# A change to a kernel

A Trainium2 kernel in raw Bass. Each change is traced through the code before it is run; then its result is given, and at the end why.

## The inputs

From the reference program:

~~~python
kernel_name = 'mk_xattn_ffn_d1_seqx_r4_30ac66'
~~~

The reference program's inputs, by name, type and shape:

~~~text
x: float32 [16, 512, 256]
ctx_1024: float32 [16, 1601, 256]
L0_xattn_Wq: float32 [256, 256]
L0_xattn_bq: float32 [256]
L0_xattn_Wk: float32 [256, 256]
L0_xattn_bk: float32 [256]
L0_xattn_Wv: float32 [256, 256]
L0_xattn_bv: float32 [256]
L0_xattn_Wo: float32 [256, 256]
L0_xattn_bo: float32 [256]
L0_ffn_Wr: float32 [256, 16]
L0_ffn_Wg: float32 [16, 256, 128]
L0_ffn_Wu: float32 [16, 256, 128]
L0_ffn_Wd: float32 [16, 128, 256]
L0_ffn_Sg: float32 [256, 256]
L0_ffn_Su: float32 [256, 256]
L0_ffn_Sd: float32 [256, 256]
~~~

## The kernel

This version passes the check below. Parts that the changes do not touch are left out, as marked.

~~~python
from contextlib import ExitStack
import concourse.bass as bass
from concourse import mybir
P = 128
F32 = mybir.dt.float32
BF16 = mybir.dt.bfloat16
I32 = mybir.dt.int32
U32 = mybir.dt.uint32
ALU = mybir.AluOpType
ACT = mybir.ActivationFunctionType
AX_X = mybir.AxisListType.X
TOP_K = 32
ROUNDS = TOP_K // 8
LN_EPS = 1e-5
GONE = -3.0e38
TPB = 4
class Count:
    def __init__(self):
        self.base, self.n = 0, 0
    def next(self):
        self.n += 1
        return self.now()
    def now(self, back=0):
        return self.base + (self.n - back)
    def at(self, base, n=0):
        self.base, self.n = base, n
def since(v, first):
    return not isinstance(v, int) or v >= first
def live(v, lag, n):
    return not isinstance(v, int) or 0 <= v - lag < n
def xattn_moe_kernel(nc, x, ctx_1024, Wq, bq, Wk, bk, Wv, bv, Wo, bo, Wr, Wg, Wu, Wd, Sg, Su, Sd, out):
    B, T, D = x.shape
    S = ctx_1024.shape[1]
    E, _, F = Wg.shape
    FS = Sg.shape[1]
    DC = D // P
    FC = FS // P
    NT = B * T // P
    SF = S // P
    SR = S - SF * P
    SC = SF + 1
    SCALE = float(D) ** -0.5
    assert T == TPB * P and D == 2 * P and F == P and FS == 2 * P and B % 4 == 0 and B >= 8 and 0 < SR < P
    EROWS = B * T + P
    MT = 2 * NT + E
    RING = 8
    TURN = 2 * RING
    assert MT % TURN == 0
    GROUPS = [list(range(g, min(g + 4, SC))) for g in range(0, SC, 4)]
    NG = len(GROUPS)
    CHUNKS = [(c, min(c + 512, S)) for c in range(0, S, 512)]
    HALF = 2 * 512
    HALVINGS = D.bit_length() - 1
    TK = 2 * ROUNDS
    RK = 19
    PREP_TURNS = DC * NG + 2 * DC
    BATCH_TURNS = TPB * (NG + 1) + PREP_TURNS + DC + 2 + 1
    MEM_TURNS = DC * NG
    MEM_EARLY, MEM_BESIDE, MEM_LATE = (), ((0,), (1,), (2, 3), (4, 5)), (6, 7)
    assert NG == 4 and DC == 2 and TPB == 2 * DC
    def rows(c):
        return P if c < SF else SR
    x_t = x.rearrange("b (j p) d -> p (b j) d", p=P)
    out_t = out.rearrange("b (j p) d -> p (b j) d", p=P)
    with ExitStack() as ctx:
        def sb(name, shape, dt=F32):
            return ctx.enter_context(nc.sbuf_tensor(name, shape, dt))
        def psum(name, shape, dt=F32):
            return ctx.enter_context(nc.psum_tensor(name, shape, dt))
        def sem(name):
            return ctx.enter_context(nc.semaphore(name))
        expert_in = nc.dram_tensor("expert_in", [E * EROWS, D], F32, kind="Internal").ap()
        expert_out = nc.dram_tensor("expert_out", [MT * P, D], F32, kind="Internal").ap()
        res = sb("res", [P, NT, D])
# ... lines 75 to 82 left out
        xn2 = sb("xn2", [P, 2, TPB, D])
# ... lines 84 to 96 left out
        meanvar2 = sb("meanvar2", [P, TPB, 2])
        rstd2 = sb("rstd2", [P, TPB])
# ... lines 99 to 103 left out
        before = sb("before", [P, P])
# ... lines 105 to 136 left out
        def weight(buf, i, w):
            return buf[:, i, w * DC * D:(w + 1) * DC * D].rearrange("p (c n) -> p c n", c=DC)
# ... lines 139 to 147 left out
        SETUP_COPIES = 7
        NWEIGHTS = 16 * 3
        PADS_PLANNED = 3
        TILES_PLANNED = PADS_PLANNED + 3 + 2 * 4 + 9
        PLAN = TILES_PLANNED + 8
# ... lines 153 to 155 left out
        def reuse(of, n):
            at[0] += n
            assert at[0] <= of.shape[1]
            return of[:, at[0] - n:at[0]]
# ... lines 160 to 209 left out
        s_turnread = sem("turn_read")
# ... lines 211 to 222 left out
        s_ln2 = sem("ln2_stats")
        s_ln2p = sem("ln2_rstd")
        s_xn2 = sem("xn2_ready")
# ... lines 226 to 230 left out
        s_scat = [sem(f"rows_scattered{i}") for i in range(2)]
        s_held = {k: sem(f"held_{k}") for k in ("pool", "dve", "pe")}
# ... lines 233 to 261 left out
        PAIR = 2 * TPB
        NP = B // 2
        def walk(eng, step, turn=None):
            for t in range(PAIR):
                step(t, t // TPB, t % TPB, t // TPB % 2)
# ... lines 267 to 279 left out
        def ewalk(eng, step):
            for i in range(TURN):
                step(i, i)
            with eng.Fori(1, MT // TURN) as p:
                for r in range(TURN):
                    step(p * TURN + r, r)
            for i in range(MT, MT + 6):
                step(i, i % TURN)
        def swalk(eng, step):
            step(0, 0)
            with eng.Fori(0, (B - 4) // 4) as p:
                for i in range(4):
                    step(p * 4 + (i + 1), (i + 1) % 2)
            for b in range(B - 3, B + 1):
                step(b, b % 2)
        def zero_pads(eng, half):
            eng.wait_ge(s_zero, 1)
            eng.wait_ge(s_plan, PADS_PLANNED)
            for e0 in range(half * E // 2, (half + 1) * E // 2, 4):
                firsts = [eng.value_load(pad_row[0:1, e:e + 1], min_val=0, max_val=(E - 1) * EROWS + B * T)
                          for e in range(e0, e0 + 4)]
                for row in firsts:
                    eng.dma_start(expert_in[bass.ds(row, P), :], zero_rows).then_inc(s_pad[half], 16)
        @block.sync
        def _(sp):
            def load_x(b):
                sp.dma_start(res[:, bass.ds(b * TPB, TPB), :], x_t[:, bass.ds(b * TPB, TPB), :]).then_inc(s_x, 16)
            def load_mem(b, par):
                src = ctx_1024[bass.ds(b, 1), :, :]
                sp.dma_start(mem[:, par, 0:SF, 0:D],
                             src[:, 0:SF * P, :].rearrange("a (c p) d -> p (a c) d", p=P)).then_inc(s_mem[par], 16)
                sp.dma_start(mem[0:SR, par, SF, 0:D],
                             src[:, SF * P:S, :].rearrange("a p d -> p (a d)")).then_inc(s_mem[par], 16)
# ... lines 313 to 325 left out
            def load_gate_up(c, done):
                for w, src in enumerate((Wg, Wu)):
                    for e in range(0, E, E // 2):
                        sp.dma_start(Wgu_sb[c][:, e:e + E // 2, w * F:(w + 1) * F],
                                     src[e:e + E // 2, c * P:(c + 1) * P, :].rearrange("e p f -> p e f")).then_inc(done, 16)
# ... lines 331 to 343 left out
            for q in range(2):
                sp.wait_ge(s_scat[q], NP * TPB * 2 * 16 + 16)
            for half in range(2):
                sp.wait_ge(s_pad[half], E // 2 * 16)
            sp.wait_ge(s_plan, TILES_PLANNED)
            def load_rows(i, r):
                row = sp.value_load(tile_row[0:1, bass.ds(i, 1)], min_val=0, max_val=(E - 1) * EROWS + B * T)
                sp.dma_start(xin[:, r, :], expert_in[bass.ds(row, P), :]).then_inc(s_ein[r], 16)
            for i in range(RING):
                load_rows(i, i)
# ... lines 354 to 357 left out
            with sp.Fori(0, NT // TPB) as p:
                sp.wait_ge(s_final, p * (2 * TPB) + 2 * TPB)
                sp.dma_start(out_t[:, bass.ds(p * TPB, TPB), :], res[:, bass.ds(p * TPB, TPB), :]).then_inc(s_out, 16)
            sp.wait_ge(s_out, NT // TPB * 16)
        @block.gpsimd
        def _(pool):
            nc.gpsimd.memset(ident[:], 0.0).then_inc(s_const, 1)
            nc.gpsimd.memset(ones[:], 1.0).then_inc(s_const, 1)
            nc.gpsimd.memset(eps[:], LN_EPS).then_inc(s_const, 1)
            nc.gpsimd.memset(minus_half[:], -0.5).then_inc(s_const, 1)
            nc.gpsimd.memset(zeros[:], 0.0).then_inc(s_const, 1)
            nc.gpsimd.memset(cum[:], 0.0).then_inc(s_const, 1)
            nc.gpsimd.memset(mem[:, :, :, D:D + 1], 1.0).then_inc(s_const, 1)
            nc.gpsimd.iota(iotaE[:], pattern=[[1, E]], base=0, channel_multiplier=0,
                           allow_small_or_imprecise_dtypes=True).then_inc(s_const, 1)
            nc.gpsimd.iota(ebase[:], pattern=[[EROWS, E]], base=0, channel_multiplier=0,
                           allow_small_or_imprecise_dtypes=True).then_inc(s_const, 1)
            for c in range(DC):
                nc.gpsimd.dma_start(Wr_sb[:, c, :], Wr[c * P:(c + 1) * P, :]).then_inc(s_scat[c], 16)
            pool.wait_ge(s_const, 9)
            nc.gpsimd.affine_select(out=ident[:], in_=ident[:], compare_op=ALU.not_equal, fill=1.0, base=0,
                                    pattern=[[-1, P]], channel_multiplier=1).then_inc(s_const, 1)
            nc.gpsimd.affine_select(out=before[:], in_=ones[:], compare_op=ALU.is_ge, fill=0.0, base=-1,
                                    pattern=[[1, P]], channel_multiplier=-1).then_inc(s_const, 1)
            def rstd_of(mv, to, stats_sem, n, done, k):
                pool.wait_ge(stats_sem, n)
                nc.gpsimd.tensor_tensor(to[:], mv[:, :, 1], eps[:], ALU.add).then_inc(done, 1)
                pool.wait_ge(done, k)
                nc.gpsimd.tensor_tensor(to[:], to[:], minus_half[:], ALU.pow).then_inc(done, 1)
            def add_bias(b):
                pool.wait_ge(s_xn, b * TPB + TPB)
                rb = res[:, bass.ds(b * TPB, TPB), :]
                nc.gpsimd.tensor_tensor(rb, rb, out_bias[:, None, :].to_broadcast([P, TPB, D]), ALU.add).then_inc(s_bias, 1)
            def row_constants(b, q):
                pool.wait_ge(s_xnT, b + 1)
                nc.gpsimd.tensor_tensor(xn[:], xn[:], w_row[:, None, :].to_broadcast([P, TPB, D]), ALU.mult).then_inc(s_xnw, 1)
                w, n = D // 2, 1
                while w > 1:
                    pool.wait_ge(s_xnw, b * HALVINGS + n)
                    nc.gpsimd.tensor_tensor(xn[:, :, 0:w], xn[:, :, 0:w], xn[:, :, w:2 * w], ALU.add).then_inc(s_xnw, 1)
                    w, n = w // 2, n + 1
                assert n == HALVINGS
                pool.wait_ge(s_xnw, b * HALVINGS + n)
                if since(b, 2):
                    pool.wait_ge(s_score, b * (2 * TPB) - 2 * TPB)
                nc.gpsimd.tensor_tensor(rowsum[:], xn[:, :, 0], xn[:, :, 1], ALU.add).then_inc(s_rowc, 1)
                pool.wait_ge(s_rowc, b * 2 + 1)
                pool.sem_inc(s_held["pool"], 1)
                nc.gpsimd.tensor_scalar(rowc[:, q, :], rowsum[:], SCALE, rowc0[:, 0:1], ALU.mult, ALU.add).then_inc(s_rowc, 1)
            rstd_of(meanvar, rstd, s_ln, 2 * TPB, s_lnp, 1)
            pool.wait_ge(s_setup_c, SETUP_COPIES)
            add_bias(0)
            row_constants(0, 0)
            def step(t, b, j, par):
                if live(t, 2, NT):
                    pool.wait_ge(s_exp, t * 2 - 2)
                    for a, z in ((0, HALF), (HALF, S)):
                        nc.gpsimd.tensor_tensor(prob[:, a:z], prob[:, a:z], rest[:, j % 2, a:z], ALU.subtract).then_inc(s_masked, 1)
                if isinstance(b, int) and b == B + 1 and j == 0:
                    pool.wait_ge(s_pv, NT)
                    nc.gpsimd.iota(iota_t, pattern=[[1, MT]], base=0, channel_multiplier=0,
                                   allow_small_or_imprecise_dtypes=True).then_inc(s_iota, 1)
                if j == 1 and live(b, -1, B):
                    rstd_of(meanvar, rstd, s_ln, b * 8 + 16, s_lnp, b * 2 + 3)
                if j == 2 and live(b, 2, B):
                    pool.wait_ge(s_route, b * RK - 2 * RK + 15)
                    for n in range(TPB):
                        if n or since(b, 3):
                            pool.wait_ge(s_cum, b * 5 - 10 + n)
                        nc.gpsimd.tensor_tensor(cum[:, n + 1, :], cum[:, n, :], chosen[:, n, :], ALU.add).then_inc(s_cum, 1)
                if j == 2 and live(b, -1, B):
                    add_bias(b + 1)
                if j == 3 and live(b, 1, B):
                    rstd_of(meanvar2, rstd2, s_ln2, b * 8, s_ln2p, b * 3 - 2)
                    mt = bass.ds(b * TPB - TPB, TPB)
                    nc.gpsimd.tensor_tensor(norm2[:, mt, 0], meanvar2[:, :, 0], zeros[:], ALU.add)
                    pool.wait_ge(s_ln2p, b * 3 - 1)
                    nc.gpsimd.tensor_tensor(norm2[:, mt, 1], rstd2[:], zeros[:], ALU.add).then_inc(s_ln2p, 1)
                if j == 3 and live(b, -1, B):
                    row_constants(b + 1, (par + 1) % 2)
                if j == 3 and live(b, 2, B):
                    pool.wait_ge(s_cum, b * 5 - 10 + TPB)
                    pool.wait_ge(s_rankc, b - 1)
                    pool.sem_inc(s_held["pool"], 1)
                    nc.gpsimd.tensor_copy(cum[:, 0, :], cum[:, TPB, :]).then_inc(s_cum, 1)
                    pool.wait_ge(s_route, b * RK - RK)
                    pool.sem_inc(s_held["pool"], 1)
                    for n in range(TPB):
                        for k in range(2):
                            nc.gpsimd.indirect_dma_start(
                                out=expert_in[:, :], out_offset=bass.IndirectOffsetOnAxis(ap=slot_i[:, par, n, k:k + 1], axis=0),
                                in_=xn2[:, par, n, :], in_offset=None).then_inc(s_scat[par], 16)
            walk(pool, step)
            for r in range(RING):
                pool.wait_ge(s_ystore[r], MT // RING * 16)
            with pool.Fori(0, NT // (2 * TPB)) as p:
                for h in range(2):
                    pool.wait_ge(s_gidx, p * 2 + h + 1)
                    pool.sem_inc(s_held["pool"], 1)
                    for r in range(TPB):
                        for k in range(2):
                            nc.gpsimd.indirect_dma_start(
                                out=gath[:, h * TPB + r, k, :], out_offset=None, in_=expert_out[:, :],
                                in_offset=bass.IndirectOffsetOnAxis(ap=gidx[:, h, r, k:k + 1], axis=0)).then_inc(s_gath[h * TPB + r], 16)
        @block.scalar
        def _(act):
            turn = Count()
            def take():
                act.wait_ge(s_turn, turn.next())
                return turnP[(turn.n - 1) % 2]
            def signal(to):
                act.wait_ge(s_turnread, turn.now())
                act.sem_inc(to, 1)
            act.wait_ge(s_bcol, 1)
            nc.scalar.activation(bcols[:].rearrange("p n c -> p (n c)"), outP[:, 0:3 * DC], ACT.Copy).then_inc(s_bcol, 1)
            act.wait_ge(s_setup_p, 1)
            nc.scalar.activation(WoT_sb, turnP[0][:].rearrange("p (c n) -> p c n", c=DC), ACT.Copy).then_inc(s_setup_c, 1)
            act.wait_ge(s_setup_p, 2)
            nc.scalar.activation(Aqk[:], turnP[1][:].rearrange("p (c n) -> p c n", c=DC), ACT.Copy).then_inc(s_setup_c, 1)
            act.wait_ge(s_setup_p, 3)
            nc.scalar.activation(a_bias[:], pvP[:, 0:DC], ACT.Copy, scale=SCALE).then_inc(s_setup_c, 1)
            nc.scalar.activation(rowc0[:], pvP[:, 16:17], ACT.Copy, scale=SCALE).then_inc(s_setup_c, 1)
            act.wait_ge(s_setup_p, 4)
            nc.scalar.activation(Cvo[:], turnP[0][:].rearrange("p (c n) -> p c n", c=DC), ACT.Copy).then_inc(s_setup_c, 1)
            act.wait_ge(s_setup_p, 5)
            nc.scalar.activation(out_bias[:], outP[:, 0:D], ACT.Copy).then_inc(s_setup_c, 1)
            nc.scalar.activation(w_row[:], outP[:, D:2 * D], ACT.Copy).then_inc(s_setup_c, 1)
            def copy_memT(q, i):
                h, g = i % DC, GROUPS[i // DC]
                w = sum(rows(c) for c in g)
                src = take()
                nc.scalar.activation(memT[:, q, h, g[0] * P:g[0] * P + w], src[:, 0:w], ACT.Copy).then_inc(s_turnread, 1)
            def copy_xnT(c):
                src = take()
                nc.scalar.activation(xnT[:, c, :], src[:], ACT.Copy).then_inc(s_turnread, 1)
                if c == DC - 1:
                    signal(s_xnT)
            def copy_qT(c):
                src = take()
                nc.scalar.activation(qT[:, c, :], src[:], ACT.Identity, scale=SCALE,
                                     bias=a_bias[:, c:c + 1]).then_inc(s_turnread, 1)
            act.wait_ge(s_setup_c, SETUP_COPIES)
            for i in range(MEM_TURNS):
                copy_memT(0, i)
            for c in range(DC):
                copy_xnT(c)
            for c in range(DC):
                copy_qT(c)
            def step(t, b, j, par):
                if live(t, 2, NT):
                    act.wait_ge(s_topk, t * TK - TK)
                    nc.scalar.activation(rest[:, j % 2, :], rest[:, j % 2, :], ACT.Exp, bias=negmax[:, j % 2:j % 2 + 1]).then_inc(s_exp, 1)
                if live(t, 0, NT):
                    if j == 0:
                        act.wait_ge(s_rowc, b * 2 + 2)
                    act.wait_ge(s_scored, t * 2 + 1)
                    if since(t, 2):
                        act.wait_ge(s_topk, t * TK - 2 * TK + 2)
                        act.wait_ge(s_exp, t * 2 - 3)
                    nc.scalar.activation(score[:, j % 2, 0:HALF], scoreP[:, 0:HALF], ACT.Identity,
                                         bias=rowc[:, par, j:j + 1]).then_inc(s_score, 1)
                    act.wait_ge(s_scored, t * 2 + 2)
                    nc.scalar.activation(score[:, j % 2, HALF:S], scoreP[:, HALF:S], ACT.Identity,
                                         bias=rowc[:, par, j:j + 1]).then_inc(s_score, 1)
                if live(t, 3, NT):
                    src = take()
                    if since(t, 4):
                        act.wait_ge(s_proj, t - 3)
                    nc.scalar.activation(attT[:], src[:, 0:D].rearrange("p (c n) -> p c n", c=DC), ACT.Copy).then_inc(s_turnread, 1)
                def beside(i):
                    if j == 0 and live(b, 2, B):
                        src = take()
                        if i < DC:
                            nc.scalar.activation(xn2T[:, i, :], src[:], ACT.Copy).then_inc(s_turnread, 1)
                        if i == 2:
                            nc.scalar.activation(logitT, src[0:E, :], ACT.Copy).then_inc(s_turnread, 1)
                        if i == 3:
                            nc.scalar.activation(logit[:], src[:, 0:TPB * E].rearrange("p (j e) -> p j e", e=E),
                                                 ACT.Copy).then_inc(s_turnread, 1)
                            signal(s_logit)
                    if j == 2 and i in (1, 2) and live(b, -1, B):
                        copy_xnT(i - 1)
                    if j == 3 and live(b, -1, B):
                        if i < DC:
                            copy_qT(i)
                        for m in MEM_BESIDE[i]:
                            copy_memT((par + 1) % 2, m)
                def copy_probT(g):
                    if live(t, 2, NT):
                        src = take()
                        if g[0] == 0 and since(t, 3):
                            act.wait_ge(s_pv, t - 2)
                        r = rows(g[-1])
                        nc.scalar.activation(probT[0:r, g[0]:g[-1] + 1, :],
                                             src[0:r, 0:len(g) * P].rearrange("p (c n) -> p c n", n=P),
                                             ACT.Copy).then_inc(s_turnread, 1)
                for g in GROUPS[:2]:
                    copy_probT(g)
                for i in range(NG - 1):
                    if i + 2 < NG:
                        copy_probT(GROUPS[i + 2])
                    beside(i)
# ... lines 560 to 563 left out
                if j == 1 and live(b, 2, B):
                    act.wait_ge(s_route, b * RK - 2 * RK + 2)
                    for n in range(TPB):
                        nc.scalar.activation(rexp[:, n, :], logit[:, n, :], ACT.Exp, bias=lneg[:, n:n + 1],
                                             accum_out=rexps[:, n:n + 1]).then_inc(s_rexp, 1)
                beside(NG - 1)
                if live(t, 2, NT):
                    act.wait_ge(s_pv, t - 1)
# ... lines 572 to 575 left out
                if j == 2 and live(b, 2, B):
                    src = take()
                    nc.scalar.activation(rank[:], src[:, 0:TPB * E].rearrange("p (j e) -> p j e", e=E),
                                         ACT.Copy).then_inc(s_turnread, 1)
                    signal(s_rankc)
                if j == 2 and live(b, -1, B):
# ... lines 582 to 592 left out
            def estep(i, r):
# ... lines 594 to 603 left out
                if live(i, 5, MT):
                    q = (r - 5) % RING
                    act.wait_ge(s_y, i - 4)
                    act.dma_start(expert_out[bass.ds(i * P - 5 * P, P), :], yout[:, q % (RING // 2), :]).then_inc(s_ystore[q], 16)
                if live(i, 4, MT):
                    q = (r - 4) % RING
# ... lines 610 to 616 left out
            def copy_xn3T(b, q):
                for c in range(DC):
                    act.wait_ge(s_turn3, b * DC + c + 1)
                    if c == 0 and since(b, 2):
                        act.wait_ge(s_sgu, b * 2 - 2)
                    nc.scalar.activation(xn3T[:, q, c, :], turnP[c][:], ACT.Copy).then_inc(s_turn3c, 1)
            def tanh_half(b, h):
                act.wait_ge(s_sgu, b * 2 + h + 1)
                if since(b, 1):
                    act.wait_ge(s_hid, b * 4 + 2 * h - 3)
                nc.scalar.activation(tanh3[:, h, :], sguP[2 * h], ACT.Tanh, scale=0.5).then_inc(s_sact, 1)
            def sstep(b, q):
                if live(b, 0, B):
                    tanh_half(b, 0)
                if live(b, -1, B):
                    copy_xn3T(b + 1, (q + 1) % 2)
                if live(b, 0, B):
                    tanh_half(b, 1)
# ... lines 635 to 637 left out
        def _(dve):
            def stats1(b, half):
                if half == 0:
                    dve.wait_ge(s_x, b * 16 + 16)
                    if since(b, 1):
                        dve.wait_ge(s_xn, b * TPB)
                    dve.sem_inc(s_held["dve"], 1)
                for n in range(2 * half, 2 * half + 2):
                    nc.vector.bn_stats(stats[:, n, :], res[:, b * TPB + n, :]).then_inc(s_ln, 1)
            def meanvar1(b):
                dve.wait_ge(s_ln, b * 8 + TPB)
                dve.sem_inc(s_held["dve"], 1)
                for n in range(TPB):
                    nc.vector.bn_aggr(meanvar[:, n, :], stats[:, n, :]).then_inc(s_ln, 1)
            def normed1(b, half):
                if half == 0:
                    dve.wait_ge(s_lnp, b * 2 + 2)
                    if since(b, 1):
                        dve.wait_ge(s_rowc, b * 2)
                for n in range(2 * half, 2 * half + 2):
                    nc.vector.tensor_scalar(xn[:, n, :], res[:, b * TPB + n, :], meanvar[:, n, 0:1], rstd[:, n:n + 1],
                                            ALU.subtract, ALU.mult).then_inc(s_xn, 1)
            dve.wait_ge(s_const, 11)
            dve.wait_ge(s_bcol, 2)
            for c in range(DC):
                nc.vector.tensor_scalar(bq_wide[:, c, :], ones[:], bcols[:, 0, c:c + 1], None, ALU.mult).then_inc(s_wide, 1)
                nc.vector.tensor_scalar(bk_wide[:, c, :], ones[:], bcols[:, 1, c:c + 1], None, ALU.mult).then_inc(s_wide, 1)
                nc.vector.tensor_scalar(bv_wide[:, c, :], ones[:], bcols[:, 2, c:c + 1], None, ALU.mult).then_inc(s_wide, 1)
            for half in range(2):
                stats1(0, half)
            meanvar1(0)
            for half in range(2):
                normed1(0, half)
            def residual(t, j, b, i):
                q, n2 = (j + 1) % 2, (j + 1) % TPB
                r = res[:, t - 3, :]
                if i == 3:
                    dve.wait_ge(s_att, t - 2)
                    if since(t, 5):
                        dve.wait_ge(s_res, t - 4)
                    nc.vector.reciprocal(rsum[:, q:q + 1], att[:, q, D:D + 1]).then_inc(s_rsum, 1)
                if i == 4:
                    dve.wait_ge(s_rsum, t - 2)
                    dve.wait_ge(s_proj, t - 2)
                    if j == 3:
                        dve.wait_ge(s_bias, b + 1)
                    nc.vector.scalar_tensor_tensor(out=r, in0=outP[:, 0:D], scalar=rsum[:, q:q + 1], in1=r,
                                                   op0=ALU.mult, op1=ALU.add).then_inc(s_res, 1)
                if i == 5:
                    dve.wait_ge(s_res, t - 2)
                    dve.sem_inc(s_held["dve"], 1)
                    nc.vector.bn_stats(stats2[:, n2, :], r).then_inc(s_ln2, 1)
                if i == 6:
                    dve.wait_ge(s_ln2, t * 2 - 5)
                    if j == 3 and live(b, 1, B):
                        dve.wait_ge(s_xn2, b * TPB)
                    dve.sem_inc(s_held["dve"], 1)
                    nc.vector.bn_aggr(meanvar2[:, n2, :], stats2[:, n2, :]).then_inc(s_ln2, 1)
            def normed2(b, pp, half):
                if half == 0:
                    dve.wait_ge(s_ln2p, b * 3 + 3)
                    if since(b, 2):
                        dve.wait_ge(s_scat[pp], (b - pp) * (TPB * 16) + 16)
                for n in range(2 * half, 2 * half + 2):
                    nc.vector.tensor_scalar(xn2[:, pp, n, :], res[:, b * TPB + n, :],
                                            meanvar2[:, n, 0:1], rstd2[:, n:n + 1],
                                            ALU.subtract, ALU.mult).then_inc(s_xn2, 1)
            def route(b, i):
                r0 = b * RK
                mt = bass.ds(b * TPB, TPB)
                if i == 3:
                    dve.wait_ge(s_rexp, b * TPB + TPB)
                    nc.vector.reciprocal(rinv[:], rexps[:]).then_inc(s_route, 1)
                    dve.sem_inc(s_held["dve"], 1)
                    for n in range(TPB):
                        nc.vector.max(rtop[:, n, :], rexp[:, n, :]).then_inc(s_route, 1)
                if i == 4:
                    dve.wait_ge(s_route, r0 + 7)
                    dve.sem_inc(s_held["dve"], 1)
                    for n in range(TPB):
                        nc.vector.max_index(ridx[:, n, :], rtop[:, n, :], rexp[:, n, :]).then_inc(s_route, 1)
                    nc.vector.tensor_tensor(gates[:, mt, :], rtop[:, :, 0:2], rinv[:, :, None].to_broadcast([P, TPB, 2]),
                                            ALU.mult).then_inc(s_route, 1)
                if i == 5:
                    dve.wait_ge(s_route, r0 + 12)
                    nc.vector.tensor_copy(choice[:], ridx[:, :, 0:2]).then_inc(s_route, 1)
                if i == 6:
                    dve.wait_ge(s_route, r0 + 13)
                    nc.vector.tensor_tensor(onehot[:], iotaE[:, None, None, :].to_broadcast([P, TPB, 2, E]),
                                            choice[:, :, :, None].to_broadcast([P, TPB, 2, E]), ALU.is_equal).then_inc(s_route, 1)
                if i == 7:
                    dve.wait_ge(s_route, r0 + 14)
                    if since(b, 1):
                        dve.wait_ge(s_rankc, b)
                    nc.vector.tensor_tensor(chosen[:], onehot[:, :, 0, :], onehot[:, :, 1, :], ALU.add).then_inc(s_route, 1)
            def place(b, par, i):
                r0 = b * RK
                mt = bass.ds(b * TPB, TPB)
                if i == 3:
                    dve.wait_ge(s_rankc, b + 1)
                    nc.vector.tensor_tensor(rank[:], rank[:], ebase[:, None, :].to_broadcast([P, TPB, E]), ALU.add).then_inc(s_route, 1)
                if i == 4:
                    dve.wait_ge(s_route, r0 + 16)
                    nc.vector.tensor_tensor(onehot[:], onehot[:], rank[:, :, None, :].to_broadcast([P, TPB, 2, E]),
                                            ALU.mult).then_inc(s_route, 1)
                if i == 5:
                    dve.wait_ge(s_route, r0 + 17)
                    nc.vector.tensor_reduce(slot[:, mt, :], onehot[:], AX_X, ALU.add).then_inc(s_route, 1)
                if i == 6:
                    dve.wait_ge(s_route, r0 + 18)
                    if since(b, 2):
                        dve.wait_ge(s_scat[par], (b - par) * (TPB * 16) + 16)
                    dve.sem_inc(s_held["dve"], 1)
                    nc.vector.tensor_copy(slot_i[:, par, :, :], slot[:, mt, :]).then_inc(s_route, 1)
            def step(t, b, j, par):
                def beside(i):
                    if j == 3 and live(b, 1, B) and i in (1, 2):
                        normed2(b - 1, (par + 1) % 2, i - 1)
                    if j == 0 and live(b, -1, B):
                        if i < 2:
                            stats1(b + 1, i)
                        if i == 2:
                            meanvar1(b + 1)
                    if j == 1 and live(b, -1, B) and i < 2:
                        normed1(b + 1, i)
                    if j == 0 and live(b, 2, B):
                        if i == 5:
                            dve.wait_ge(s_logit, b - 1)
                            nc.vector.tensor_reduce(lneg[:], logit[:], AX_X, ALU.max).then_inc(s_route, 1)
                        if i == 6:
                            dve.wait_ge(s_route, b * RK - 2 * RK + 1)
                            nc.vector.tensor_scalar(lneg[:], lneg[:], -1.0, None, ALU.mult).then_inc(s_route, 1)
                    if j == 1 and live(b, 2, B):
                        route(b - 2, i)
                    if j == 2 and live(b, 2, B):
                        place(b - 2, par, i)
                    if live(t, 3, NT):
                        residual(t, j, b, i)
                if live(t, 0, NT):
                    q, k0 = j % 2, t * TK
                    dve.wait_ge(s_score, t * 2 + 2)
                    if since(t, 2):
                        dve.wait_ge(s_exp, t * 2 - 2)
                        dve.wait_ge(s_masked, t * 2 - 2)
                    dve.sem_inc(s_held["dve"], 1)
                    nc.vector.max(best[:, q, 0:8], score[:, q, :]).then_inc(s_topk, 1)
                    beside(0)
                    dve.wait_ge(s_topk, k0 + 1)
                    nc.vector.tensor_scalar(negmax[:, q:q + 1], best[:, q, 0:1], -1.0, None, ALU.mult).then_inc(s_neg, 1)
                    nc.vector.match_replace(rest[:, q, :], best[:, q, 0:8], score[:, q, :], GONE).then_inc(s_topk, 1)
                    beside(1)
                    for n in range(1, ROUNDS):
                        b8 = best[:, q, 8 * n:8 * n + 8]
                        dve.wait_ge(s_topk, k0 + 2 * n)
                        dve.sem_inc(s_held["dve"], 1)
                        nc.vector.max(b8, rest[:, q, :]).then_inc(s_topk, 1)
                        beside(2 * n)
                        dve.wait_ge(s_topk, k0 + 2 * n + 1)
                        dve.sem_inc(s_held["dve"], 1)
                        nc.vector.match_replace(rest[:, q, :], b8, rest[:, q, :], GONE).then_inc(s_topk, 1)
                        beside(2 * n + 1)
                else:
                    for i in range(2 * ROUNDS):
                        beside(i)
            walk(dve, step)
            done = Count()
            def then(ins):
                ins.then_inc(s_plan, 1)
                dve.wait_ge(s_plan, done.next())
# ... lines 807 to 812 left out
            assert done.n == PADS_PLANNED
            then(nc.vector.tensor_scalar(tiles_i[:], count, 1.0 / P, (P - 1.0) / P - 0.5 + 0.5 / P, ALU.mult, ALU.add))
            then(nc.vector.tensor_copy(tiles, tiles_i[:]))
            then(nc.vector.tensor_copy(incl[0], tiles))
# ... lines 817 to 845 left out
            def estep(i, r):
                if live(i, 2, MT):
# ... lines 848 to 852 left out
                    nc.vector.scalar_tensor_tensor(out=ehid[:, q, :], in0=etanh[:, q, :], scalar=1.0, in1=g,
                                                   op0=ALU.add, op1=ALU.mult).then_inc(s_eh, 1)
                    dve.wait_ge(s_eh, i * 2 - 3)
                    nc.vector.scalar_tensor_tensor(out=ehid[:, q, :], in0=ehid[:, q, :], scalar=0.5, in1=u,
                                                   op0=ALU.mult, op1=ALU.mult).then_inc(s_eh, 1)
                if live(i, 3, MT):
                    q = (r - 3) % 2
# ... lines 860 to 864 left out
            def norm3(b):
                if since(b, 1):
                    dve.wait_ge(s_turn3, b * DC)
                for n in range(TPB):
                    tile = b * TPB + n
                    nc.vector.tensor_scalar(xn[:, n, :], res[:, tile, :], norm2[:, tile, 0:1], norm2[:, tile, 1:2],
                                            ALU.subtract, ALU.mult).then_inc(s_xn3, 1)
            def hidden(b, h):
                dve.wait_ge(s_sact, b * 2 + h + 1)
                if h == 0 and since(b, 1):
                    dve.wait_ge(s_sdown, b * DC)
                nc.vector.scalar_tensor_tensor(out=hid[:, h, :], in0=tanh3[:, h, :], scalar=1.0, in1=sguP[2 * h],
                                               op0=ALU.add, op1=ALU.mult).then_inc(s_hid, 1)
                dve.wait_ge(s_hid, b * 4 + 2 * h + 1)
                nc.vector.scalar_tensor_tensor(out=hid[:, h, :], in0=hid[:, h, :], scalar=0.5, in1=sguP[2 * h + 1],
                                               op0=ALU.mult, op1=ALU.mult).then_inc(s_hid, 1)
            def add_shared(b):
                for c, bank in enumerate(yP):
                    dve.wait_ge(s_sdown, b * DC + c + 1)
                    rb = res[:, bass.ds(b * TPB + 2 * c, 2), :]
                    nc.vector.tensor_tensor(rb, bank[:].rearrange("p (m d) -> p m d", m=2), rb, ALU.add).then_inc(s_shared, 1)
            def indices(b, h):
                nc.vector.tensor_copy(gidx[:, h, :, :], yrow_i[:, bass.ds(b * TPB, TPB), :]).then_inc(s_gidx, 1)
            def add_up(b, h):
                dve.wait_ge(s_shared, b * DC + DC)
                for r in range(TPB):
                    tile = b * TPB + r
                    rr = res[:, tile, :]
                    dve.wait_ge(s_gath[h * TPB + r], (b - h) * 16 + 32)
                    for k in range(2):
                        if k:
                            dve.wait_ge(s_final, tile * 2 + 1)
                        nc.vector.scalar_tensor_tensor(out=rr, in0=gath[:, h * TPB + r, k, :], scalar=gates[:, tile, k:k + 1], in1=rr,
                                                       op0=ALU.mult, op1=ALU.add).then_inc(s_final, 1)
            def sstep(b, q):
                if live(b, 0, B):
# ... lines 901 to 920 left out
        def _(pe):
# ... lines 922 to 928 left out
            def product(to, terms):
                for n, (lhsT, rhs) in enumerate(terms):
                    mm = pe.matmul(to, lhsT, rhs, start=(n == 0), stop=(n == len(terms) - 1))
                return mm
# ... lines 933 to 947 left out
            pe.wait_ge(s_setup_c, SETUP_COPIES)
            turn = Count()
            def give(after=None):
                n = turn.next()
                if after is not None:
                    pe.wait_ge(s_turnread, after)
                elif not isinstance(n, int) or n > 2:
                    pe.wait_ge(s_turnread, turn.now(2))
                return turnP[(turn.n - 1) % 2]
            def turn_mem(b, q, i):
                h, g = i % DC, GROUPS[i // DC]
                if i == 0:
                    pe.wait_ge(s_mem[q], (b - q) * 16 + 32)
                to = give()
                for n, c in enumerate(g):
                    mm = pe.transpose(to[:, n * P:n * P + rows(c)], mem[0:rows(c), q, c, h * P:(h + 1) * P],
                                      ident[0:rows(c), 0:rows(c)])
                mm.then_inc(s_turn, 1)
            def turn_rows(src, c):
                to = give()
                for n in range(TPB):
                    mm = pe.transpose(to[:, n * P:(n + 1) * P], src(n, c), ident[:])
                mm.then_inc(s_turn, 1)
            def query(c):
                product(give()[:], [(Aqk[:, k, c * P:(c + 1) * P], xnT[:, k, :]) for k in range(DC)]).then_inc(s_turn, 1)
            def xn_part(n, c):
                return xn[:, n, c * P:(c + 1) * P]
            for i in range(MEM_TURNS):
                turn_mem(0, 0, i)
            pe.wait_ge(s_xn, TPB)
            for c in range(DC):
                turn_rows(xn_part, c)
            pe.wait_ge(s_turnread, turn.now())
            for c in range(DC):
                query(c)
            def step(t, b, j, par):
                if live(t, 0, NT):
                    if since(t, 1):
                        pe.wait_ge(s_score, t * 2)
                    for n, (a, z) in enumerate(CHUNKS):
                        if j == 0:
                            after = DC * (NG - 1 - n) if since(t, 1) else 0
                            pe.wait_ge(s_turnread, turn.now(after))
                        mm = product(scoreP[:, a:z], [(qT[:, k, j * P:(j + 1) * P], memT[:, par, k, a:z]) for k in range(DC)])
                        if z in (HALF, S):
                            mm.then_inc(s_scored, 1)
                if live(t, 3, NT):
                    pe.wait_ge(s_att, t - 2)
                    to = give()
                    attT_copied = turn.now()
                    for c in range(DC):
                        mm = pe.transpose(to[:, c * P:(c + 1) * P], att[:, (j - 3) % 2, c * P:(c + 1) * P], ident[:])
                    mm.then_inc(s_turn, 1)
                def turn_prob(g):
                    to = give()
                    for n, c in enumerate(g):
                        mm = pe.transpose(to[0:rows(c), n * P:(n + 1) * P], prob[:, c * P:c * P + rows(c)], ident[:])
                    mm.then_inc(s_turn, 1)
                    return turn.now()
                def xn2_part(n, c):
                    return xn2[:, par, n, c * P:(c + 1) * P]
                marks = {}
                def beside(i):
                    if j == 0 and live(b, 2, B):
                        if i == 0:
                            pe.wait_ge(s_xn2, b * TPB - TPB)
                        if i < DC:
                            turn_rows(xn2_part, i)
                            marks["xn2T"] = turn.now()
                        if i == 2:
                            if isinstance(b, int) and b == 2 or not isinstance(b, int):
                                for c in range(DC):
                                    pe.wait_ge(s_scat[c], 16)
                            product(give(marks["xn2T"])[0:E, :], [(Wr_sb[:, k, :], xn2T[:, k, :]) for k in range(DC)]).then_inc(s_turn, 1)
                            marks["logitT"] = turn.now()
                        if i == 3:
                            to = give(marks["logitT"])
                            pe.sem_inc(s_held["pe"], 1)
                            for n in range(TPB):
                                mm = pe.transpose(to[:, n * E:(n + 1) * E], logitT[:, n * P:(n + 1) * P], ident[0:E, 0:E])
                            mm.then_inc(s_turn, 1)
                    if j == 2 and i in (1, 2) and live(b, -1, B):
                        if i == 1:
                            pe.wait_ge(s_xn, b * TPB + 2 * TPB)
                        turn_rows(xn_part, i - 1)
                    if j == 3 and live(b, -1, B):
                        if i < DC:
                            query(i)
                        for m in MEM_BESIDE[i]:
                            turn_mem(b + 1, (par + 1) % 2, m)
                copied = []
                if live(t, 2, NT):
                    pe.wait_ge(s_masked, t * 2 - 3)
                    copied = [turn_prob(g) for g in GROUPS[:2]]
                if live(t, 3, NT):
                    pe.wait_ge(s_turnread, attT_copied)
                    if since(t, 4):
                        pe.wait_ge(s_res, t - 3)
                    product(outP[:, 0:D], [(attT[:, k, :], Cvo[:, k, :]) for k in range(DC)]).then_inc(s_proj, 1)
                if live(t, 2, NT):
                    mq = par if j >= 2 else (par + 1) % 2
                    if since(t, 3):
                        pe.wait_ge(s_att, t - 2)
                for i, g in enumerate(GROUPS):
                    if live(t, 2, NT):
                        pe.wait_ge(s_turnread, copied[i])
                        for c in g:
                            mm = pe.matmul(pvP[:, 0:D + 1], probT[0:rows(c), c, :], mem[0:rows(c), mq, c, :],
                                           start=(c == 0), stop=(c == SC - 1))
                        if i == NG - 1:
                            mm.then_inc(s_pv, 1)
                        if i + 2 < NG:
                            if i == 0:
                                pe.wait_ge(s_masked, t * 2 - 2)
# ... lines 1062 to 1069 left out
                if j == 2 and live(b, -1, B):
                    for m in MEM_EARLY:
                        turn_mem(b + 1, (par + 1) % 2, m)
                if isinstance(b, int) and b == B + 1 and j == 2:
                    pe.wait_ge(s_score, 2 * NT)
# ... lines 1075 to 1079 left out
            walk(pe, step, turn)
            pe.wait_ge(s_turnread, turn.now())
            pe.wait_ge(s_plan, TILES_PLANNED)
            pe.wait_ge(s_res, NT)
            pe.wait_ge(s_late, 144)
            expert = {}
            def know(i, r, lag):
                if live(i, lag, MT) and r - lag not in expert:
                    expert[r - lag] = pe.value_load(tile_expert[0:1, bass.ds(i - lag, 1)], min_val=0, max_val=E - 1)
            def estep(i, r):
# ... lines 1090 to 1093 left out
                if live(i, 2, MT):
# ... lines 1095 to 1097 left out
                    if since(i, 4):
                        pe.wait_ge(s_eh, i * 2 - 6)
                    product(guP[q][:, 0:2 * F], [(xinT[:, q, k, :], Wgu_sb[k][:, bass.ds(e_gu, 1), :]) for k in range(DC)]).then_inc(s_gu, 1)
                if r < TURN - 1:
                    know(i + 1, r + 1, 2)
# ... lines 1103 to 1110 left out
                if live(i, 4, MT):
                    q = r % 2
                    pe.wait_ge(s_ehTc, i - 3)
                    if since(i, 6):
                        pe.wait_ge(s_y, i - 5)
                    product(yP[q][:, 0:D], [(ehidT[:, q, :], Wd_sb[:, bass.ds(expert[r - 4], 1), :])]).then_inc(s_ydone, 1)
                if live(i, 3, MT):
                    q = (r - 3) % 2
# ... lines 1119 to 1127 left out
            def turn_xn3(b):
                pe.wait_ge(s_xn3, b * TPB + TPB)
                if since(b, 1):
                    pe.wait_ge(s_turn3c, b * DC)
                for c in range(DC):
                    for n in range(TPB):
                        mm = pe.transpose(turnP[c][:, n * P:(n + 1) * P], xn_part(n, c), ident[:])
                    mm.then_inc(s_turn3, 1)
            def gate_up(b, q, h):
                if h == 0:
                    pe.wait_ge(s_turn3c, b * DC + DC)
                if since(b, 1):
                    pe.wait_ge(s_hid, b * 4 + 2 * h - 2)
                for w in range(2):
                    f = w * FS + h * P
                    mm = product(sguP[2 * h + w], [(Sgu_sb[:, k, f:f + P], xn3T[:, q, k, :]) for k in range(DC)])
                mm.then_inc(s_sgu, 1)
            def down(b):
                pe.wait_ge(s_hid, b * 4 + 4)
                if since(b, 1):
                    pe.wait_ge(s_shared, b * DC)
                for c, bank in enumerate(yP):
                    for m in range(2):
                        n = 2 * c + m
                        mm = product(bank[:, m * D:(m + 1) * D],
                                     [(hid[:, f, n * P:(n + 1) * P], Sd_sb[:, f, :]) for f in range(FC)])
                    mm.then_inc(s_sdown, 1)
            def sstep(b, q):
                if live(b, 0, B):
                    gate_up(b, q, 0)
                if live(b, 1, B):
                    down(b - 1)
                if live(b, -1, B):
                    turn_xn3(b + 1)
                if live(b, 0, B):
                    gate_up(b, q, 1)
            turn_xn3(0)
            swalk(pe, sstep)
_INS = ["x", "ctx_1024", "L0_xattn_Wq", "L0_xattn_bq", "L0_xattn_Wk", "L0_xattn_bk", "L0_xattn_Wv", "L0_xattn_bv",
        "L0_xattn_Wo", "L0_xattn_bo", "L0_ffn_Wr", "L0_ffn_Wg", "L0_ffn_Wu", "L0_ffn_Wd", "L0_ffn_Sg", "L0_ffn_Su", "L0_ffn_Sd"]
def kernel(**inputs):
# ... lines 1169 to 1174 left out
    for name in _INS:
        a = _np.ascontiguousarray(inputs[name])
        arrays[f"in_{name}_dram"] = a
        args.append(nc.dram_tensor(f"in_{name}_dram", a.shape, _mybir.dt.from_np(a.dtype), kind="ExternalInput").ap())
    shape = _np.shape(inputs["x"])
    args.append(nc.dram_tensor("out_0_dram", shape, _mybir.dt.float32, kind="ExternalOutput").ap())
# ... lines 1181 to 1184 left out
~~~

## The check

Each version is built for the chip and then run in the instruction-level simulator with its race detector on. The run must end, and the outputs must be finite and agree with the reference within bounds. A version can fail by a data race, a semaphore race, a deadlock, NaN or inf, wrong values, a read of memory that it has not written, or a refusal by the build. The simulator fills memory that was never written with NaN and refuses most reads of bytes that still belong to an earlier tile.

## Change 1, to the kernel above

~~~diff
--- before.py
+++ after.py
@@ -429,6 +429,16 @@
                     add_bias(b + 1)
                 if j == 3 and live(b, 1, B):
                     rstd_of(meanvar2, rstd2, s_ln2, b * 8, s_ln2p, b * 3 - 2)
+                    pp = (par + 1) % 2
+                    pool.wait_ge(s_ln2p, b * 3 - 1)
+                    if since(b, 3):
+                        pool.wait_ge(s_scat[pp], (b - 1 - pp) * (TPB * 16) + 16)
+                    pool.sem_inc(s_held["pool"], 1)
+                    nc.gpsimd.tensor_tensor(xn2[:, pp], res[:, bass.ds(b * TPB - TPB, TPB), :],
+                                            meanvar2[:, :, 0:1].to_broadcast([P, TPB, D]), ALU.subtract).then_inc(s_xn2, 1)
+                    pool.wait_ge(s_xn2, b * 2 - 1)
+                    nc.gpsimd.tensor_tensor(xn2[:, pp], xn2[:, pp], rstd2[:, :, None].to_broadcast([P, TPB, D]),
+                                            ALU.mult).then_inc(s_xn2, 1)
                     mt = bass.ds(b * TPB - TPB, TPB)
                     nc.gpsimd.tensor_tensor(norm2[:, mt, 0], meanvar2[:, :, 0], zeros[:], ALU.add)
                     pool.wait_ge(s_ln2p, b * 3 - 1)
@@ -690,18 +700,9 @@
                 if i == 6:
                     dve.wait_ge(s_ln2, t * 2 - 5)
                     if j == 3 and live(b, 1, B):
-                        dve.wait_ge(s_xn2, b * TPB)
+                        dve.wait_ge(s_xn2, b * 2)
                     dve.sem_inc(s_held["dve"], 1)
                     nc.vector.bn_aggr(meanvar2[:, n2, :], stats2[:, n2, :]).then_inc(s_ln2, 1)
-            def normed2(b, pp, half):
-                if half == 0:
-                    dve.wait_ge(s_ln2p, b * 3 + 3)
-                    if since(b, 2):
-                        dve.wait_ge(s_scat[pp], (b - pp) * (TPB * 16) + 16)
-                for n in range(2 * half, 2 * half + 2):
-                    nc.vector.tensor_scalar(xn2[:, pp, n, :], res[:, b * TPB + n, :],
-                                            meanvar2[:, n, 0:1], rstd2[:, n:n + 1],
-                                            ALU.subtract, ALU.mult).then_inc(s_xn2, 1)
             def route(b, i):
                 r0 = b * RK
                 mt = bass.ds(b * TPB, TPB)
@@ -751,8 +752,6 @@
                     nc.vector.tensor_copy(slot_i[:, par, :, :], slot[:, mt, :]).then_inc(s_route, 1)
             def step(t, b, j, par):
                 def beside(i):
-                    if j == 3 and live(b, 1, B) and i in (1, 2):
-                        normed2(b - 1, (par + 1) % 2, i - 1)
                     if j == 0 and live(b, -1, B):
                         if i < 2:
                             stats1(b + 1, i)
@@ -1010,7 +1009,7 @@
                 def beside(i):
                     if j == 0 and live(b, 2, B):
                         if i == 0:
-                            pe.wait_ge(s_xn2, b * TPB - TPB)
+                            pe.wait_ge(s_xn2, b * 2 - 2)
                         if i < DC:
                             turn_rows(xn2_part, i)
                             marks["xn2T"] = turn.now()
~~~

### Trace

**1. The hunks.**
- Pool, `step`, j==3 with `live(b, 1, B)`: two `nc.gpsimd.tensor_tensor` instructions now write `xn2[:, pp]` from `res`, `meanvar2` and `rstd2`. They add waits on `s_ln2p`, `s_scat[pp]` and `s_xn2`, and two `s_xn2` increments per batch. They sit between `rstd_of` and the two `norm2` instructions.
- DVE `residual`, i==6, j==3: the wait on `s_xn2` goes from `b * TPB` to `b * 2`.
- DVE `normed2` is removed. With it go its waits `s_ln2p, b * 3 + 3` and `s_scat[pp]`, and its four `s_xn2` increments per batch.
- DVE `beside`: the call of `normed2` is removed.
- PE `beside`, j==0, i==0: the wait goes from `b * TPB - TPB` to `b * 2 - 2`.

**2. Counts on `s_xn2`.** Pool is the only printed incrementer now. For b=1 (batch 0) the subtract gives 1, and `pool.wait_ge(s_xn2, b * 2 - 1)` asks 1. The multiply gives 2. For b=4 (batch 3) the values are 7 and 8, and the wait asks 7. For b=B the last value is 2B. PE at b=2, j==0 needs batch 0 and asks 2. At b=5 it needs batch 3 and asks 8. At b=B+1 it asks 2B. All of these are exact, with a single ordered incrementer and no other engine filling the count.

**3. Parity and shapes.** `par` is b % 2, so `pp=(par+1)%2` is the parity of batch b-1. `xn2[:, pp]` is [128, 4, 256]. `res[:, bass.ds(b * TPB - TPB, TPB), :]` is [128, 4, 256]. `meanvar2[:, :, 0:1]` is [128, 4, 1], broadcast over 256, and `rstd2[:, :, None]` does the same. All operands are SBUF tensors, so GpSimd never touches PSUM. Subtract and multiply of fp32 by GpSimd `tensor_tensor` match the old arithmetic `(res - mean) * rstd`. Nothing here is refused on its face.

**4. Does Pool read finished inputs?** `rstd_of(meanvar2, rstd2, s_ln2, b * 8, ...)` waits for 8b. Each tile gives one `bn_stats` and one `bn_aggr` increment, so 8b is exactly batches 0 to b-1. The residual writes of `res` for those tiles precede their `bn_stats` through `dve.wait_ge(s_res, t - 2)`. `rstd2` is complete at `s_ln2p` = 3b-1: two increments this trip on top of 3(b-1). `pool.wait_ge(s_ln2p, b * 3 - 1)` is therefore exact. For b=1 it is 2.

**5. Reuse of `xn2`.** At b=3 (batch 2, pp=0), `pool.wait_ge(s_scat[pp], (b - 1 - pp) * (TPB * 16) + 16)` asks 2*64+16 = 144. That is 16 for the `Wr` load plus 4*2*16 = 128 for batch 0's scatter. At b=4 (batch 3, pp=1) it asks (3-1)*64+16 = 144 again, which is right for batch 1. Batch b-3 was scattered in Pool's own step of b-1, earlier on the queue, so the wait can be met.

PE's reads of the old contents come before that scatter. The scatter waits on `s_route`, which follows `s_logit`, which follows the transposes of `xn2`. The order closes there.

**6. Deadlock?** Pool at b=1, j==3 (t=7) needs `s_ln2` = 8. DVE reaches it at t=6, i==6 (tile 3). DVE at t=7, i==6 asks `s_xn2` >= 2, which Pool gives after the `s_ln2` wait. Before that, Pool needs `s_exp, t * 2 - 2` = 12 for its `s_masked` pair. ACT gives it from tile 5's top-k, which DVE finished in the step before. For b=B, t=4B+3 and `live(t, 3, NT)` fails, so DVE has no `residual` there. No cycle is found in the printed lines.

**7. What left with `normed2`.** The old chain was: Pool reads `meanvar2` for `norm2[:, mt, 0]`; Pool issues `norm2[:, mt, 1]`, which increments `s_ln2p` to 3b; DVE's `normed2` waits for 3(b-1)+3 = 3b; only then does it increment `s_xn2` and go on. The removed wait therefore put DVE behind the `norm2` instructions. Does the new wait `dve.wait_ge(s_xn2, b * 2)` do the same?

Pool's order for b=1 is now:
- `rstd_of`, leaving `s_ln2p` at 2.
- the subtract, leaving `s_xn2` at 1.
- the multiply, leaving `s_xn2` at 2.
- `nc.gpsimd.tensor_tensor(norm2[:, mt, 0], meanvar2[:, :, 0], zeros[:], ALU.add)`, with no increment.
- `norm2[:, mt, 1]`, leaving `s_ln2p` at 3.

The `norm2[:, mt, 0]` instruction reads `meanvar2[:, 0:4, 0]` after the increment that DVE waits for.

**8. DVE's write at the same point.** At t=7 (b=1, j=3), `n2 = (j + 1) % TPB` = 0 and the tile is 4. At i==6 DVE waits for `s_ln2` >= 9 (its own count) and `s_xn2` >= 2, then runs `nc.vector.bn_aggr(meanvar2[:, n2, :], stats2[:, n2, :])`. That overwrites `meanvar2[:, 0, 0]`, which Pool's copy still has to read for batch 0. The same pair arises for b=4 (t=19, wait 8) and up to b=B-1.

**9. Does some other wait order the two?** DVE's waits in that step for other engines' work are checked one by one.
- `s_masked, t * 2 - 2` = 12: Pool signals it at the head of its step 7, before the copy.
- `s_bias, b + 1` = 2: `add_bias(1)` ran at b=0, j==2, earlier still.
- `s_score` and `s_exp` come from ACT. For batch b, ACT depends on `s_rowc` = 2b+2, from `row_constants(b)` in the preceding batch's step.
- `s_proj` and `s_att`: PE and ACT work on earlier tiles; every path back to Pool, such as `s_masked`, is again from before the copy.
- `s_rowc` for batch b+1 follows the copy in Pool's queue, but DVE takes it at j==1 of the next batch, after the write.
- `s_held["dve"]` is only incremented, with no printed wait.

Nothing puts the copy before the write. The Trainium skill's big-picture page says engines run in parallel and synchronize only through semaphores, so the queues give no cross-engine order.

**10. Remaining places.** The second `norm2` instruction reads `rstd2`, which only Pool writes, and waits for 3b-1, so it reads the finished value and DVE does not overwrite it. The PE transposes see a finished `xn2` by step 2. Lines left out (parts of `step`, `sstep` and `estep`) do not touch Pool's j==3 branch or DVE's `residual`, which are both printed whole.

**11. Weighing.** Counts, parity, arithmetic and progress hold. The fault is write-after-read on `meanvar2[:, 0, 0]`: Pool's `norm2[:, mt, 0]` read against DVE's `bn_aggr`, first at b=1. DVE's long top-k may place the write later in time, so values might well survive. No increment orders the pair on any schedule, though, and a race detector that follows semaphores should report it. The forecast is a data race.

Verdict before the run: it fails with a data race (chance of passing: 8 in 100).

### Result

The version failed with a data race.

~~~text
RaceCondition: Single-core race (core 0)
WRITE(meanvar2) without proper synchronization with prior op READ(meanvar2) which is Pool instruction #64, but this WRITE is only synchronized with Pool instructions through #63.
Prior Instruction I-704 :  PL TensorTensor out=[dt.float32@norm2_set:[[128, 128], [2, 4]]] in=[dt.float32@meanvar2_set:[[8, 128], [2, 4]], dt.float32@zeros_set:[[4, 128], [1, 4]]] op=AluOpType.add 
Current Instruction I-3875 : DVE BNStatsAggregate out=[dt.float32@meanvar2_set:[[8, 128], [1, 2]]] in=[dt.float32@stats2_set:[[24, 128], [1, 6]]]  update:S[ln2_stats]++1
~~~

## Trying a fix

Steps 7 to 9 found this: Pool #64 is the `norm2[:, mt, 0]` read of `meanvar2`, and #63 the multiply whose increment DVE's `s_xn2, b * 2` counts before `bn_aggr`. The repair must put both `norm2` instructions ahead of that counted increment.

~~~diff
--- before.py
+++ after.py
@@ -430,6 +430,9 @@
                 if j == 3 and live(b, 1, B):
                     rstd_of(meanvar2, rstd2, s_ln2, b * 8, s_ln2p, b * 3 - 2)
+                    mt = bass.ds(b * TPB - TPB, TPB)
+                    nc.gpsimd.tensor_tensor(norm2[:, mt, 0], meanvar2[:, :, 0], zeros[:], ALU.add)
+                    pool.wait_ge(s_ln2p, b * 3 - 1)
+                    nc.gpsimd.tensor_tensor(norm2[:, mt, 1], rstd2[:], zeros[:], ALU.add).then_inc(s_ln2p, 1)
                     pp = (par + 1) % 2
-                    pool.wait_ge(s_ln2p, b * 3 - 1)
                     if since(b, 3):
                         pool.wait_ge(s_scat[pp], (b - 1 - pp) * (TPB * 16) + 16)
@@ -440,8 +443,4 @@
                     nc.gpsimd.tensor_tensor(xn2[:, pp], xn2[:, pp], rstd2[:, :, None].to_broadcast([P, TPB, D]),
                                             ALU.mult).then_inc(s_xn2, 1)
-                    mt = bass.ds(b * TPB - TPB, TPB)
-                    nc.gpsimd.tensor_tensor(norm2[:, mt, 0], meanvar2[:, :, 0], zeros[:], ALU.add)
-                    pool.wait_ge(s_ln2p, b * 3 - 1)
-                    nc.gpsimd.tensor_tensor(norm2[:, mt, 1], rstd2[:], zeros[:], ALU.add).then_inc(s_ln2p, 1)
                 if j == 3 and live(b, -1, B):
                     row_constants(b + 1, (par + 1) % 2)
~~~

The multiply's increment now follows every Pool read of `meanvar2`, so `s_xn2, b * 2` covers them. All counts stay, and `s_ln2p, b * 3 - 1` still precedes both uses of `rstd2`. For the last batch, `s_xn2` reaches DVE through PE and `s_logit`, which covers its `norm2` writes. No wait is new. The main risk is a dependency in left-out lines that the removed `normed2` wait had served. Chance of passing: 88 in 100.

The patched version passed the check.

The run confirms the new order: with both `norm2` instructions ahead of the subtract and the multiply, the pair is ordered and no second fault shows. The try asked for more than was needed: of the two, only the `norm2[:, mt, 0]` instruction reads `meanvar2`, so only that one had to come ahead of the counted increment. A wait of DVE for `s_ln2p` at `b * 3` before `bn_aggr` would also order the pair, with Pool's order left as it was. The patched version was not run on a chip.

The patch cures the fault and leaves the normalization on Pool. It gives up only the earlier start of the two `xn2` instructions, which now follow the two copies in Pool's queue.

## Why change 1 failed

The deciding rule comes from the Trainium skill's big-picture page: engines synchronize only through semaphores, and unsynchronized access to the same memory is a real hazard. A counted increment releases the waiter whether or not a later read has run.

Before the change, `normed2` protected the copy through its wait for `s_ln2p` at 3b. A chip could be harmed too: the mean of a batch's tile 0 in `norm2` could become the next batch's.

The trace in hindsight. The forecast of a data race was right, by the right cause. Steps 7 to 9 decided it: the removed `s_ln2p` wait, Pool's new order, and the search for any other edge.

Step 6 is false in "which DVE finished in the step before": tile 5's top-k belongs to DVE's step t=5, two steps before t=7 (`s_topk` 48 = 6 tiles times 8). Its conclusion is unaffected.

Step 6 also rested on left-out lines: one `s_exp` increment per tile is printed, while the waits count two. The first run left open whether the failing version would otherwise have ended. The patched version, which keeps the new counts on `s_xn2`, ran to the end with right values.

To carry over. When work moves from one engine to another and a wait goes with it, list every earlier read and write that the old wait covered, including those of neighbouring instructions that raise no semaphore. Check that each one that still conflicts with a later access is ordered before it, by the new increment or by another wait.
